# A change to a kernel

A Trainium2 kernel in raw Bass. Each change is traced through the code before it is run; then its result is given, and at the end why.

## The inputs

From the reference program:

~~~python
kernel_name = 'mk_flamingo_gated_d4_seqx_r8_5fb62d'
~~~

The reference program's inputs, by name, type and shape:

~~~text
x: float32 [4, 256, 256]
itok_BxS_13_99985: int32 [4, 256]
ctx_2048: float32 [4, 256, 256]
mask_Bx1xSxS_fk0: float32 [4, 1, 256, 256]
g_xattn: float32 [4]
g_ffn: float32 [4]
L0_ffn_gate_w: float32 [32, 256]
L0_ffn_Wg: float32 [32, 256, 96]
L0_ffn_Wu: float32 [32, 256, 96]
L0_ffn_Wd: float32 [32, 96, 256]
L0_ffn_cWg: float32 [16, 256, 128]
L0_ffn_cWu: float32 [16, 256, 128]
L0_ffn_cWd: float32 [16, 128, 256]
L1_xattn_Wq: float32 [256, 256]
L1_xattn_bq: float32 [256]
L1_xattn_Wkv: float32 [256, 512]
L1_xattn_bkv: float32 [512]
L1_xattn_Wp: float32 [256, 256]
L1_xattn_bp: float32 [256]
L1_ffn_gate_weight: float32 [128, 256]
L1_ffn_gate_up_proj: float32 [48, 192, 256]
L1_ffn_down_proj: float32 [48, 256, 96]
L1_ffn_old_to_new: int32 [128]
L2_xattn_Wq: float32 [256, 256]
L2_xattn_Wk: float32 [256, 256]
L2_xattn_Wv: float32 [256, 256]
L2_xattn_Wo: float32 [256, 256]
L2_xattn_gate: float32 [1, 32, 1, 1]
L2_ffn_gate_w: float32 [2, 256]
L2_ffn_w_gate: float32 [2, 1024, 256]
L2_ffn_w_up: float32 [2, 1024, 256]
L2_ffn_w_down: float32 [2, 256, 1024]
L3_ffn_w_gate: float32 [256, 8]
L3_ffn_w_gate_up: float32 [8, 256, 256]
L3_ffn_w_down: float32 [8, 128, 256]
L3_ffn_w_sh_gate_up: float32 [256, 1024]
L3_ffn_w_sh_down: float32 [512, 256]
~~~

## The kernel

This version passes the check below. Parts that the changes do not touch are left out, as marked.

~~~python
from contextlib import ExitStack
import numpy as np
import concourse.bass as bass
from concourse import mybir
F32 = mybir.dt.float32
# ... lines 6 to 11 stand in the diff
RMAX = bass.bass_isa.ReduceOp.max
P = 128
D = 256
KT = D // P
B, S = 4, 256
T = B * S
NT = T // P
HALF = 512
LAYERS = 8
FFN = {0: (0, 8), 1: (8, 40), 5: (48, 16), 7: (64, 12)}
BLOCKS = 76
SELECTED = [1]
SEL_BLOCKS = max(FFN[l][1] for l in SELECTED)
# ... lines 25 to 31 left out
ROUTER = {1: (0, 32, 4), 3: (32, 128, 8), 5: (160, 2, 1), 7: (162, 8, 2)}
ROUTER_COLS = 170
KEPT = 48
CAP = 96
INTER3 = 96
QUAD = 4
QUADS = KEPT // QUAD
CHUNKS = QUAD * CAP // P
QS = QUAD * CAP
# ... lines 41 to 46 left out
WS = 64.0
CS = 256.0
# ... lines 49 to 84 left out
ADAPTER_HEADS = (0, 2, 1, 3)
AMAX = 256.0
# ... lines 87 to 93 stand in the diff
            return ctx.enter_context(nc.sbuf_tensor(name, shape, dt))
        def sem(name):
            return ctx.enter_context(nc.semaphore(name))
        s2_all = ctx.enter_context(nc.psum_tensor("s2_all", [P, 6, 512], F32))
        bank = [s2_all[:, i, :] for i in range(6)]
        s2 = [s2_all[:, 2 * i:2 * i + 2, :].rearrange("p a k -> p (a k)") for i in range(S2_BUFS)]
        bank += [ctx.enter_context(nc.psum_tensor(f"bank{i}", [P, 512], F32)) for i in range(6, 8)]
        bank16 = [b[:, :].bitcast(F16) for b in bank]
# ... lines 102 to 106 left out
        c_hi = sb("c_hi", [P, KT, T], F16)
        c_lo = sb("c_lo", [P, KT, T], F16)
# ... lines 109 to 115 left out
        sel = sb("sel", [P, SEL_BLOCKS * P], F16)
        cwt = sb("cwt", [P, T], F16)
# ... lines 118 to 124 left out
        ident16 = sb("ident16", [P, P], F16)
        zeros16 = sb("zeros16", [P, HALF], F16)
# ... lines 127 to 133 left out
        rstd = sb("rstd", [P, NT])
        eps = sb("eps", [P, 1])
# ... lines 136 to 142 stand in the diff
        small = sb("small", [P, 8, P])
        region = sb("region", [P, 6 * NT * D])
# ... lines 145 to 186 left out
        ag = sb("ag", [P, 16 * T], F16)
# ... lines 188 to 210 left out
        ahl = region[:, 2 * R:2 * R + NT * NSPLIT * VC].bitcast(F16).rearrange("p (a t c) -> p a t c", a=2, t=NT)
        mask_sb = ffbuf[:, 0:2 * T].rearrange("p (b q k) -> p b q k", b=B, q=2)
        masked = ffbuf[:, 2 * T:3 * T].rearrange("p (s h k) -> p s h k", s=2, h=2)
        amax_f = small[:, 7, 8:16].rearrange("p (t h) -> p t h", t=2)
# ... lines 215 to 231 stand in the diff
               .rearrange("p (a c d) -> p a c d", a=2, c=CHUNKS) for b in range(2)]
        we_odd = region[:, 0:QUAD * EW].bitcast(F16).rearrange("p (a j n) -> p a j n", a=2, j=QUAD)
# ... lines 234 to 242 left out
        s_map = sem("s_map")
# ... lines 244 to 277 left out
        m_new = sem("m_new")
# ... lines 279 to 327 left out
        s3_w = sem("s3_w")
        s3_xh = sem("s3_xh")
# ... lines 330 to 338 stand in the diff
        s3_hid = sem("s3_hid")
        s3_hh = sem("s3_hh")
        s3_hl = sem("s3_hl")
        s3_y = sem("s3_y")
# ... lines 343 to 349 stand in the diff
        we_hi = sem("we_hi")
        we_lo = sem("we_lo")
        G = {}
# ... lines 353 to 364 left out
        def expert_of(l, blk):
            done = 0
# ... lines 367 to 378 left out
        def resident_part(n):
            name, k, c = resident[n]
            src, hi, lo, scale = {"c": (ctxf, c_hi, c_lo, CS), "aw": (awf, aw_hi, aw_lo, WS),
# ... lines 382 to 384 left out
        def _(sp):
# ... lines 386 to 388 left out
            sp.dma_start(ident[:, :], k_ident).then_inc(s_first, 16)
# ... lines 390 to 417 left out
            def turn_heads4(g, kind):
                s = g % 2
                src, dst = staging[kind][s], turned[s][kind]
                staged, done = ((a4_qst, a4_qt), (a4_kst, a4_kt), (a4_akst, a4_akt))[kind]
# ... lines 422 to 426 left out
                sp.dma_start(dst.rearrange("p (t q) -> p t q", t=NT), src.rearrange("p t h c -> p (t h c)"),
                             transpose=True).then_inc(done, 16)
# ... lines 429 to 459 left out
            def turn_chunks(q):
                for c in range(CHUNKS):
                    sp.wait_ge(s3_hot, q * CHUNKS + c + 1)
# ... lines 463 to 470 stand in the diff
                expert_load(e)
# ... lines 472 to 481 stand in the diff
            weight_blocks(first5 + 1, RUN_BLOCKS // RING)
            sp.wait_ge(ln_var, LAYERS + 1)
# ... lines 484 to 486 left out
        def _(pool):
            n_own = [0]
            def split(blk, j, l):
# ... lines 490 to 494 left out
                nc.gpsimd.tensor_tensor(lo, w, hi, ALU.subtract).then_inc(w_split, 1)
# ... lines 496 to 511 left out
            def experts3():
                for e in range(QUAD):
# ... lines 514 to 517 left out
                        pool.wait_ge(blk_done, 2 * (FFN[1][0] + FFN[1][1]))
                    nc.gpsimd.tensor_tensor(hi, w, ws_col[:, 0:1].broadcast_to([P, EW]), ALU.mult).then_inc(s_we, 1)
# ... lines 520 to 525 stand in the diff
                pool.wait_ge(a2_kv, 1)
                pool.wait_ge(a2_v16, 1)
                nc.gpsimd.memset(scratch[:, 2:3], 0.0).then_inc(G[2, "free"], 1)
                def stage(g, s, peeled):
                    c = bass.ds(g * 64, 64)
# ... lines 531 to 553 left out
            def attention4():
                def stage_keys(g, kind, part):
                    s, c = g % 2, slice(g * 32, g * 32 + 32)
                    dst, done = staging[kind][s], (None, a4_kst, a4_akst)[kind]
                    v = (None, kn, akn)[kind][:, :, c].rearrange("p t (h d) -> p t h d", h=HPG)
                    if part == 0:
                        if g > 1:
                            pool.wait_ge((None, a4_kt, a4_akt)[kind], 16 * (g - 1))
# ... lines 562 to 582 left out
                def adapter_values():
# ... lines 584 to 599 left out
                    nc.gpsimd.tensor_tensor(hl[1], part, hl[0], ALU.subtract).then_inc(a4_vst, 1)
                def low_part(n):
# ... lines 602 to 610 left out
                    nc.gpsimd.tensor_tensor(hl[:, HALF:2 * HALF], p, hl[:, 0:HALF], ALU.subtract).then_inc(a4_lo, 1)
# ... lines 612 to 629 left out
                pool.wait_ge(s3_w, 1)
                for a_ in range(2):
                    nc.gpsimd.memset(v9[:, a_, :, :].rearrange("p t (h c) -> p (t h) c", c=VC)[:, :, ones:VC], VS * (1 - a_))
# ... lines 633 to 639 stand in the diff
                n_pieces[0] += 6
# ... lines 641 to 670 left out
            for l in range(NLAYERS):
                if l == 5:
                    pool.wait_ge(s3_y, QUADS * CHUNKS)
# ... lines 674 to 685 left out
        def _(pe):
            def mm3(outp, pairs, first=True, last=True):
                steps = [(a, c) for a, b, c, d in pairs] + [(a, d) for a, b, c, d in pairs] + \
                        [(b, c) for a, b, c, d in pairs]
                for n, (lhs, rhs) in enumerate(steps):
                    m = nc.tensor.matmul(outp, lhs, rhs, start=(first and n == 0),
                                         stop=(last and n == len(steps) - 1), skip_group_check=True)
                return m
# ... lines 694 to 707 left out
            def router(l):
                c0, ne, _ = ROUTER[l]
                for i in range(NT):
                    pairs = [(*x_tile(i)[k], rw_hi[:, k, c0:c0 + ne], rw_lo[:, k, c0:c0 + ne]) for k in range(KT)]
                    m = mm3(bank[(6 if l in EXPERTS else 4) + i // 4][:, (i % 4) * P:(i % 4) * P + ne], pairs)
                m.then_inc(s_logit, 1)
            def transpose_weights(l):
# ... lines 715 to 721 stand in the diff
                    pe.wait_ge(m_old, h + 1)
                    for i in range(4 * h, 4 * h + 4):
                        m = nc.tensor.transpose(bank16[6 - 2 * h][:, i * P:(i + 1) * P], old3[:, 2, i, :], ident16[:, :])
                    m.then_inc(m_oldt, 1)
            def count_picks():
# ... lines 727 to 731 left out
                m.then_inc(m_new, 1)
# ... lines 733 to 745 left out
            def map_weights():
                pe.wait_ge(m_oldc, 3)
                for i in range(NT):
                    t = slice(i * P, (i + 1) * P)
                    c = slice(i * KEPT, (i + 1) * KEPT)
                    nc.tensor.matmul(bank[7][:, c], old3t[:, 0, t], o2n_map, start=True, stop=False)
                    m = nc.tensor.matmul(bank[7][:, c], old3t[:, 1, t], o2n_map, start=False, stop=True)
                m.then_inc(m_new, 1)
            def ffn(l):
# ... lines 755 to 769 left out
                def combine(it, k):
                    h = k % 2
                    pe.wait_ge(s_silu, it * UNITS + (k + 1))
                    c = it * (RING * P) + (k // 2 - first) * P
                    w = sel[:, c:c + P] if isinstance(c, int) else sel[:, bass.ds(c, P)]
                    nc.tensor.matmul(bank[2 * h + 2 - PRODUCTS[l]][:, :], w, cwt[:, h * HALF:(h + 1) * HALF],
                                     start=True, stop=True, skip_group_check=True).then_inc(s_cw, 1)
                def down(it, k):
                    s, h, d0 = k // 2, k % 2, PRODUCTS[l] * D
                    pe.wait_ge(s_hl, it * UNITS + (k + 1))
                    for t in range(4):
                        i = 4 * h + t
                        pair = (hid_hi[:, h, t * P:(t + 1) * P], hid_lo[:, h, t * P:(t + 1) * P],
# ... lines 783 to 790 left out
                for b in range(4, 8):
                    nc.tensor.matmul(bank[b][:, :], zeros16[:, 0:P], zeros16[:, :], start=True, stop=True,
                                     skip_group_check=True)
# ... lines 794 to 810 left out
                down(it1 - 1, UNITS - 1)
# ... lines 812 to 853 stand in the diff
                            sl = slice(j * CAP, (j + 1) * CAP)
                            pairs = []
                            for k in range(KT):
                                c = slice((2 * k + a) * INTER3, (2 * k + a + 1) * INTER3)
                                pairs.append((hi[:, c], lo[:, c], xe[q % 2][:, 0, k, sl], xe[q % 2][:, 1, k, sl]))
                            m = mm3(bank[a][0:INTER3, sl], pairs)
                    m.then_inc(s3_u, 1)
# ... lines 861 to 872 stand in the diff
                        m = nc.tensor.matmul(bank[4 + i // 2][:, (i % 2) * D:(i % 2 + 1) * D],
                                             hot_t[q % 2][:, c, i * P:(i + 1) * P], y16[q % 2][:, a, c, :],
                                             start=False, stop=False, skip_group_check=True)
                    return m
                def chunk_ready(q, c):
                    pe.wait_ge(s3_yl, CHUNKS * q + c + 1)
                    pe.wait_ge(s3_hot_t[q % 2], 16 * CHUNKS * (q // 2 + 1))
                def combine(q):
                    for c in range(CHUNKS):
                        chunk_ready(q, c)
                        for i in range(NT):
                            m = add_tile(q, c, i)
                    m.then_inc(s3_c, 1)
                def combine_last(q):
                    for c in range(CHUNKS):
                        chunk_ready(q, c)
                    for h in range(2):
# ... lines 890 to 913 stand in the diff
                halves = 2 * blocks
# ... lines 915 to 928 left out
                def down(n):
# ... lines 930 to 937 left out
                    for t in range(4):
                        i = 4 * h + t
                        pair = (hid_hi[:, h, t * P:(t + 1) * P], hid_lo[:, h, t * P:(t + 1) * P],
# ... lines 941 to 1055 left out
            def attention4():
# ... lines 1057 to 1060 left out
                def scores(n, k):
                    if n < L4_ALL:
                        g, u = n // L4_UNITS, n % L4_UNITS
                        s, i, pair = g % 2, u // 2, u % 2
# ... lines 1065 to 1087 left out
                def values(n):
                    g, u = n // L4_UNITS, n % L4_UNITS
                    s, i, pair = g % 2, u // 2, u % 2
# ... lines 1091 to 1119 left out
                def adapter_values(k, parts):
# ... lines 1121 to 1128 left out
                    for qt in parts:
# ... lines 1130 to 1132 left out
                        if whole(k):
                            for kt in range(2):
                                w = kt * S + qt * P
                                mm = nc.tensor.matmul(o, pa_t[n_whole(k) % PA_BUFS][:, w:w + P],
                                                      av_w[:, 2 * b + kt, vw], start=(kt == 0), stop=(kt == 1),
                                                      skip_group_check=True)
# ... lines 1139 to 1161 left out
            def fp8_gemm():
                for h in range(2):
# ... lines 1164 to 1171 left out
                    for i in range(4 * h, 4 * h + 4):
                        b = i // 2
                        for k in range(KT):
                            m = nc.tensor.matmul(bank[i][:, k * D:(k + 1) * D], xt_hi[:, k, i * P:(i + 1) * P],
                                                 cq6[:, k, b * D:(b + 1) * D], start=True, stop=True,
                                                 skip_group_check=True)
# ... lines 1178 to 1203 left out
        def _(act):
# ... lines 1205 to 1218 left out
            def ffn(l):
# ... lines 1220 to 1236 left out
                nc.scalar.activation(cwt[:, :], bank16[6], ACT.Copy).then_inc(s_cwt, 1)
# ... lines 1238 to 1245 left out
            def ffn_out(l):
                first, blocks = FFN[l]
                halves = 2 * blocks
                def gate(n):
# ... lines 1250 to 1253 left out
                    nc.scalar.activation(silu[:, h, :], bank[2 * h][:, :], ACT.Silu, scale=XW).then_inc(s_silu, 1)
                def hidden(n):
# ... lines 1256 to 1259 left out
                    nc.scalar.activation(hid_hi[:, h, :], hid[:, h, :], ACT.Copy).then_inc(s_hh, 1)
# ... lines 1261 to 1263 left out
                for n in range(halves):
# ... lines 1265 to 1269 left out
                    if l == 0 and n < UNITS:
                        if n == 0:
                            act.wait_ge(s_const, 16 * LOADS)
                        src, hi, lo, scale = resident_part(n)
                        nc.scalar.activation(hi, src, ACT.Copy, scale=scale).then_inc(s_setup_act, 1)
            def tokens3():
# ... lines 1276 to 1287 stand in the diff
                        if q > 1:
# ... lines 1289 to 1295 stand in the diff
                m.then_inc(m_oldc, 1)
                for q in range(QUADS):
                    act.wait_ge(s3_u, q + 1)
                    if q > 1:
                        act.wait_ge(s3_hid, q - 1)
                    nc.scalar.activation(silu3[q % 2], bank[0][0:INTER3, 0:QS], ACT.Silu, scale=XW).then_inc(s3_silu, 1)
                    act.wait_ge(s3_hid, q + 1)
                    if q > 1:
                        act.wait_ge(s3_y, CHUNKS * (q - 1))
# ... lines 1305 to 1311 stand in the diff
                        if c == 2:
# ... lines 1313 to 1320 stand in the diff
                    k, c = b // 2, slice((b % 2) * HALF, (b % 2 + 1) * HALF)
                    nc.scalar.activation(xt_hi[:, k, c], bank[b][:, :], ACT.Identity,
                                         scale=small[:, 3, 64 + k:65 + k] if l == 2 else CS).then_inc(G[l, "oh"], 1)
            def context4(first, end):
                for u in range(first, end):
                    n, b = u // 4, u % 4
                    act.wait_ge(a4_c, u + 1)
                    nc.scalar.activation((akn, avn)[n][:, 2 * b:2 * b + 2, :].rearrange("p t d -> p (t d)"),
                                         bank[CTX_BANKS[u]][:, :], ACT.Copy, scale=CW * (KS, 1.0)[n]).then_inc(a4_ce, 1)
            def context2():
                for b in range(4):
                    act.wait_ge(a2_k, b + 1)
                    nc.scalar.activation(kraw[:, 2 * b:2 * b + 2, :].rearrange("p t d -> p (t d)"), bank[b][:, :],
                                         ACT.Copy, scale=CW).then_inc(a2_ke, 1)
                for b in range(4):
                    act.wait_ge(a2_v, b + 1)
                    c, h = b // 2, b % 2
                    nc.scalar.activation(vt[:, c, h * HALF:(h + 1) * HALF], bank[b][:, :], ACT.Identity,
                                         bias=bias_v[:, c:c + 1], scale=CW).then_inc(a2_vt, 1)
            def attention2():
# ... lines 1341 to 1346 left out
                def copy_group(g, s, n):
                    act.wait_ge(G[2, "tp"], g * 2 + (n + 1))
                    nc.scalar.activation(turned[s][n], bank16[7], ACT.Copy).then_inc(G[2, "te"], 1)
                for n in range(2):
                    copy_group(0, 0, n)
                for n in range(L2_ALL):
# ... lines 1353 to 1357 left out
                    nc.scalar.activation(p2[n % P2_BUFS], s2[n % S2_BUFS], ACT.Exp,
                                         bias=small[:, 1, s * L2_UNITS + v:s * L2_UNITS + v + 1],
                                         scale=scale_g[s][:, 0, i, h:h + 1],
# ... lines 1361 to 1365 left out
            def attention4():
# ... lines 1367 to 1405 left out
                for n in range(L4_ALL + ADAPTER_LAG):
# ... lines 1407 to 1418 left out
                    if n < L4_ALL and act_casts(n):
# ... lines 1420 to 1422 left out
                        nc.scalar.activation(p4_hl[n % HL_BUFS][:, 0:HALF], p4[n % P4_BUFS].rearrange("p h k -> p (h k)"),
                                             ACT.Copy).then_inc(a4_hia, 1)
# ... lines 1425 to 1435 left out
            def selector_load(l):
                first, blocks = FFN[l]
                act.dma_start(sel[:, 0:blocks * P], k_sel[:, first * P:(first + blocks) * P]).then_inc(s_sel, 16)
            for l in range(NLAYERS):
# ... lines 1440 to 1449 left out
                if l == 3:
                    act.wait_ge(ln_xn, 3 * NT + 1)
                    act.dma_start(o2n_r, o2n_row.partition_broadcast(P)).then_inc(s_map, 16)
# ... lines 1453 to 1460 stand in the diff
                    tokens3()
                    for h in range(2):
                        act.wait_ge(m_oldt, h + 1)
                        c = slice(h * HALF, (h + 1) * HALF)
                        nc.scalar.activation(old3t[:, 2, c], bank16[6 - 2 * h][:, c], ACT.Copy).then_inc(m_oldc, 1)
# ... lines 1466 to 1483 left out
        def _(dve):
            n_own = [0]
            def link(ins):
                n_own[0] += 1
                ins.then_inc(s_v, 1)
                dve.wait_ge(s_v, n_own[0])
# ... lines 1490 to 1525 left out
            def router(l, part):
# ... lines 1527 to 1541 left out
                if part == 0:
                    link(nc.vector.memset(logits[:, :, pad:pad + 8], BIG))
# ... lines 1544 to 1550 stand in the diff
                    link(nc.vector.tensor_scalar(o2n_map, iota, o2n_f, None, ALU.is_equal))
# ... lines 1552 to 1600 left out
                if part == 3 and l == 1:
                    pair = weights[:, :, 0:32].rearrange("p t (c g) -> p t c g", g=2)
                    link(nc.vector.tensor_tensor(weights[:, :, 32:48], pair[:, :, :, 0], pair[:, :, :, 1], ALU.add))
                    link(nc.vector.tensor_scalar(weights[:, :, 32:48], weights[:, :, 32:48], SMALL, None, ALU.mult))
            def tokens3():
                nc.vector.tensor_scalar(g3[:, :], g_tanh[:, 3:4], 1.0 / YS, None, ALU.mult)
                dve.wait_ge(s3_xh, 1)
                nc.vector.scalar_tensor_tensor(out=x16[1], in0=xn[:, :, :], scalar=XS, in1=x16[0], op0=ALU.mult,
                                               op1=ALU.subtract).then_inc(s3_x, 1)
            def count_keys():
                dve.wait_ge(m_new, 1)
# ... lines 1612 to 1615 left out
                link(nc.vector.scalar_tensor_tensor(out=key3, in0=bank[5][:, 0:NT * KEPT].rearrange("p (t e) -> p t e", t=NT),
                                                    scalar=1.0, in1=key3, op0=ALU.add, op1=ALU.mult))
            def new_weights():
# ... lines 1619 to 1642 stand in the diff
                def weights_low(q):
                    for e in range(QUAD * q, QUAD * (q + 1)):
                        hi, lo = expert_weights(e)
                        dve.wait_ge(we_hi, e - QUAD + 1)
# ... lines 1647 to 1696 stand in the diff
                                                           in1=xb, op0=ALU.mult, op1=ALU.add)
                    link(m)
                    measure(4, 4 * h, 4 * h + 4)
            def ffn(l):
# ... lines 1701 to 1705 left out
                nc.vector.tensor_tensor(wsplit[:, :, 64:P], weights[:, :, :], wsplit[:, :, 0:64],
                                        ALU.subtract).then_inc(s_ws, 1)
                def unit(it, k, fresh):
# ... lines 1709 to 1718 left out
                    nc.vector.tensor_tensor(hid_lo[:, h, :], hid[:, h, :], hid_hi[:, h, :], ALU.subtract).then_inc(s_hl, 1)
# ... lines 1720 to 1735 left out
            def ffn_out(l):
# ... lines 1737 to 1765 left out
                def low_part(n):
                    src, hi, lo, scale = resident_part(n)
# ... lines 1768 to 1815 left out
            def context2(k):
                sv, rv, svs = small[:, 3, 0:2], small[:, 3, 2:4], small[:, 3, 64:66]
                heads = kn.rearrange("p t (h d) -> p (t h) d", d=L2_DIM)
                step, inv = small[:, 5, :], small[:, 6, :]
# ... lines 1820 to 1848 left out
            def attention2():
                heads = kn.rearrange("p t (h d) -> p (t h) d", d=L2_DIM)
                step = small[:, 5, :].unsqueeze(2).broadcast_to([P, NT * L2_HEADS, L2_DIM])
# ... lines 1852 to 1863 left out
                step, inv = small[:, 4, :], small[:, 6, :]
# ... lines 1865 to 1903 left out
            def attention4():
# ... lines 1905 to 1960 left out
                def normalise(g, half):
                    def step(ins, n):
# ... lines 1963 to 2092 left out
def selector():
    sel = np.zeros((P, BLOCKS * P), np.float16)
    def put(l, rows):
        c = FFN[l][0] * P + np.arange(len(rows))
        sel[rows, c] = 1.0
# ... lines 2098 to 2110 left out
def kernel(**inputs):
# ... lines 2112 to 2121 left out
        return np.concatenate([cols(gate), down if up is None else cols(up), down], axis=2)
# ... lines 2123 to 2149 left out
    arrays = {
# ... lines 2151 to 2164 left out
        "k_sel": selector(),
        "k_rope": rope_tables(),
        "k_ident": np.eye(P, dtype=np.float32),
        "k_ident16": np.eye(P, dtype=np.float16),
        "k_tri": np.concatenate([np.triu(np.ones((P, P)), 1), np.ones((P, P))], axis=1).astype(np.float16),
# ... lines 2170 to 2175 stand in the diff
    for name, v in arrays.items():
        v = np.ascontiguousarray(v)
        feed[f"in_{name}"] = v
        args.append(nc.dram_tensor(f"in_{name}", v.shape, mybir.dt.from_np(v.dtype), kind="ExternalInput").ap())
    out = nc.dram_tensor("out_x", (P, NT, D), F32, kind="ExternalOutput").ap()
# ... lines 2181 to 2184 left out
~~~

## The check

Each version is built for the chip and then run in the instruction-level simulator with its race detector on. The run must end, and the outputs must be finite and agree with the reference within bounds. A version can fail by a data race, a semaphore race, a deadlock, NaN or inf, wrong values, a read of memory that it has not written, or a refusal by the build. The simulator fills memory that was never written with NaN and refuses most reads of bytes that still belong to an earlier tile. The race detector takes semaphore waits and drains, with what follows from them, as order. Queue order serves between TensorE's matmuls and transposes, except in the row-tile case below; on another engine it does not order a compute instruction's write after an earlier compute instruction's read, whatever the distance. It also counts as data races, when nothing orders them, two engines on one PSUM bank and 32-partition quadrant, reads included; two matmuls from different row tiles of one tiling mode into one bank and quadrant; and two Pool instructions in which different Q7 cores both read or both write the same 16 partitions, the cores being counted from each operand's start partition. A wait on an engine's compute instruction covers its earlier compute instructions. Most reads of SBUF or PSUM bytes last written under another tensor's name are refused, padding included.

## Change 1, to the kernel above

~~~diff
--- before.py
+++ after.py
@@ -6,6 +6,7 @@
 F16 = mybir.dt.float16
 I16 = mybir.dt.int16
 I32 = mybir.dt.int32
+U32 = mybir.dt.uint32
 ALU = mybir.AluOpType
 ACT = mybir.ActivationFunctionType
 AX = mybir.AxisListType
@@ -87,7 +88,7 @@
 AW_COLS = {"l2q": 0, "l2k": 256, "l2v": 512, "l2p": 768, "l4q": 1024, "l4k": 1280, "l4v": 1536, "l4o": 1792}
 AWN = 2048
 def build(nc, w_blocks, w_experts, w_router, w_attn, x_in, ctxt, tok_ids, mask, g_all, l2_bias_rows, l2_bias_v,
-          l4_gate, o2n_col, o2n_row, k_sel, k_rope, k_ident, k_ident16, k_tri, k_iota, k_slot, k_pick, out):
+          l4_gate, o2n_col, o2n_row, k_sel, k_rope, k_ident, k_ident16, k_tri, k_iota, k_slot, k_pick, k_token, out):
     ctx = ExitStack()
     with ctx:
         def sb(name, shape, dt=F32):
@@ -136,7 +137,7 @@
         ws_col = sb("ws_col", [P, 1])
         scratch = sb("scratch", [P, 3])
         weights = sb("weights", [P, NT, 64])
-        wsplit = sb("wsplit", [P, NT, P], F16)
+        wsplit = sb("wsplit", [P, NT, 3 * 64], F16)
         ids_i = sb("ids_i", [P, NT], I32)
         ids = sb("ids", [P, NT])
         id_ge = sb("id_ge", [P, 3, NT])
@@ -215,17 +216,22 @@
         scales = small[:, 4:6, :].rearrange("p a (t h) -> p a t h", t=NT)
         scale_g = [small[:, 6, s * 64:(s + 1) * 64].rearrange("p (a t h) -> p a t h", a=2, t=NT)
                    for s in range(2)]
-        slot_no = sb("slot_no", [P, CAP])
+        slot_no = cwt[:, 2 * NT * KEPT:2 * NT * KEPT + 2 * CAP].bitcast(F32)
+        token = sb("token", [P, 1])
         pick3 = sb("pick3", [P, CHUNKS, 2])
-        w_slot = sb("w_slot", [P, 2, CHUNKS])
+        w_slot = sb("w_slot", [P, 4, CHUNKS])
+        slot_idx = sb("slot_idx", [P, 2, CHUNKS], U32)
         w_pair = sb("w_pair", [P, CHUNKS, 2])
         g3 = sb("g3", [P, 1])
         key3 = cwt[:, 0:2 * NT * KEPT].bitcast(F32).rearrange("p (t e) -> p t e", t=NT)
-        x16 = [sel[:, a * NT * D:(a + 1) * NT * D].rearrange("p (t d) -> p t d", t=NT) for a in range(2)]
-        hot = [ag[:, 3 * b * T:3 * (b + 1) * T].rearrange("p (c t s) -> p c t s", c=CHUNKS, t=NT) for b in range(2)]
-        hot_t = [ag[:, (6 + 3 * b) * T:(9 + 3 * b) * T].rearrange("p (c t) -> p c t", c=CHUNKS) for b in range(2)]
-        xe = [ag[:, 12 * T + 4 * b * QS:12 * T + 4 * (b + 1) * QS].rearrange("p (a k s) -> p a k s", a=2, k=KT)
-              for b in range(2)]
+        x16 = [c[:, :, :].rearrange("p k t -> p (k t)").rearrange("p (t d) -> p t d", t=NT) for c in (c_hi, c_lo)]
+        rows = nc.dram_tensor("rows", (T, 2 * D), F16, kind="Internal").ap()
+        hot = [ag[:, 3 * b * T:3 * (b + 1) * T].rearrange("p (c t s) -> p c t s", c=CHUNKS, t=NT) for b in range(3)]
+        hot_t = [ag[:, (9 + 3 * b) * T:(12 + 3 * b) * T].rearrange("p (c t) -> p c t", c=CHUNKS) for b in range(2)]
+        xe = [sel[:, 4 * b * QS:4 * (b + 1) * QS].rearrange("p (a k s) -> p a k s", a=2, k=KT) for b in range(2)]
+        o = 8 * QS
+        x_rows = [sel[:, o + n * 2 * D:o + (n + 1) * 2 * D] for n in range(4)] + \
+                 [ag[:, 15 * T + n * 2 * D:15 * T + (n + 1) * 2 * D] for n in range(2)]
         silu3 = [ffbuf[0:INTER3, b * QS:(b + 1) * QS] for b in range(2)]
         hid3 = [ffbuf[0:INTER3, (2 + b) * QS:(3 + b) * QS] for b in range(2)]
         y16 = [ffbuf[:, 4 * QS + b * CHUNKS * D:4 * QS + (b + 1) * CHUNKS * D].bitcast(F16)
@@ -330,9 +336,11 @@
         s3_x = sem("s3_x")
         s3_hot = sem("s3_hot")
         s3_hot_t = [sem(f"s3_hot_t{b}") for b in range(2)]
-        s3_g = sem("s3_g")
-        s3_gh = sem("s3_gh")
-        s3_gl = sem("s3_gl")
+        s3_table = sem("s3_table")
+        s3_rows = sem("s3_rows")
+        s3_slot = sem("s3_slot")
+        s3_idx = sem("s3_idx")
+        s3_xe = sem("s3_xe")
         s3_ws = sem("s3_ws")
         s3_u = sem("s3_u")
         s3_silu = sem("s3_silu")
@@ -343,7 +351,6 @@
         s3_yh = sem("s3_yh")
         s3_yl = sem("s3_yl")
         s3_c = sem("s3_c")
-        s3_half = sem("s3_half")
         we_land = [sem(f"we_land{j}") for j in range(QUAD)]
         we_first = sem("we_first")
         s_we = sem("s_we")
@@ -463,8 +470,21 @@
                     if q > 1:
                         sp.wait_ge(s3_c, q - 1)
                     sp.dma_start(hot_t[q % 2][:, c, :].rearrange("p (k t) -> p k t", k=NT),
-                                 hot[q % 2][:, c, :, :].rearrange("p t s -> p (t s)"),
+                                 hot[q % 3][:, c, :, :].rearrange("p t s -> p (t s)"),
                                  transpose=True).then_inc(s3_hot_t[q % 2], 16)
+            def write_rows():
+                for a, done in enumerate((s3_xh, s3_x)):
+                    sp.wait_ge(done, 1)
+                    sp.dma_start(rows.rearrange("(t p) (a d) -> a p t d", p=P, a=2)[a], x16[a]).then_inc(s3_table, 16)
+            def turn_rows(q):
+                sp.wait_ge(s3_rows, 16 * CHUNKS * (q + 1))
+                if q > 1:
+                    sp.wait_ge(s3_u, q - 1)
+                if q:
+                    sp.wait_ge(s3_xe, 16 * CHUNKS * q)
+                for c in range(CHUNKS):
+                    sp.dma_start(xe[q % 2][:, :, :, c * P:(c + 1) * P].rearrange("p a k s -> p (a k) s"),
+                                 x_rows[q % 2 * CHUNKS + c], transpose=True).then_inc(s3_xe, 16)
             first5 = FFN[5][0] // RING
             weight_blocks(1, first5)
             for e in range(QUAD):
@@ -472,10 +492,15 @@
             turn_probabilities2()
             for e in range(QUAD, 2 * QUAD):
                 expert_load(e)
+            write_rows()
+            for q in range(2):
+                turn_rows(q)
             for q in range(QUADS):
                 turn_chunks(q)
                 for e in range(QUAD * (q + 2), min(QUAD * (q + 3), KEPT)):
                     expert_load(e)
+                if q + 2 < QUADS:
+                    turn_rows(q + 2)
             sp.wait_ge(we_lo, KEPT - QUAD)
             weight_blocks(first5, first5 + 1)
             turn_probabilities4()
@@ -520,6 +545,19 @@
                     nc.gpsimd.tensor_scalar(w, w, WS, None, ALU.mult).then_inc(s_we, 1)
                     pool.wait_ge(s_we, 2 * e + 2)
                     nc.gpsimd.tensor_tensor(lo, w, hi, ALU.subtract).then_inc(we_first, 1)
+                for q in range(QUADS):
+                    pool.wait_ge(s3_idx, q + 1)
+                    if q:
+                        pool.wait_ge(s3_rows, 16 * CHUNKS * q)
+                    else:
+                        pool.wait_ge(s3_table, 32)
+                    if q > 1:
+                        pool.wait_ge(s3_xe, 16 * CHUNKS * (q - 1))
+                    for c in range(CHUNKS):
+                        nc.gpsimd.indirect_dma_start(
+                            out=x_rows[q % 2 * CHUNKS + c], out_offset=None, in_=rows,
+                            in_offset=bass.IndirectOffsetOnAxis(ap=slot_idx[:, q % 2, c:c + 1], axis=0)
+                        ).then_inc(s3_rows, 16)
             def carry_wait(c):
                 nc.gpsimd.tensor_tensor(scratch[:, c:c + 1], ws_col[:, :], ws_col[:, :], ALU.mult)
             def attention2():
@@ -633,7 +671,7 @@
                     nc.gpsimd.memset(ahl[:, a_, :, :].rearrange("p t (h c) -> p (t h) c", c=VC)[:, :, ones:VC], 1.0 - a_)
                 nc.gpsimd.memset(av_w[:, :, :].rearrange("p t (g c) -> p (t g) c", c=VC)[:, :, ones:VC], 1.0)
                 adapter_values()
-                pool.wait_ge(s3_c, QUADS)
+                pool.wait_ge(s3_c, QUADS + 1)
                 for s in range(2):
                     for kind in range(3):
                         nc.gpsimd.memset(staging[kind][s][:, :, :, 24:32], 0.0).then_inc(a4_piece, 1)
@@ -715,7 +753,7 @@
                 f = SELECTED.index(l)
                 pe.wait_ge(s_ws, f + 1)
                 for i in range(NT):
-                    m = nc.tensor.transpose(bank16[6][:, i * P:(i + 1) * P], wsplit[:, i, :], ident16[:, :])
+                    m = nc.tensor.transpose(bank16[6][:, i * P:(i + 1) * P], wsplit[:, i, 0:P], ident16[:, :])
                 m.then_inc(s_cwt_ps, 1)
             def turn_picks():
                 for h in range(2):
@@ -812,42 +850,22 @@
             def experts3():
                 turn_picks()
                 count_picks()
-                pe.wait_ge(s3_x, 1)
-                def slot_weights(q):
+                def slots(q, b, o, a0, a1):
                     for c in range(CHUNKS):
                         e = QUAD * q + c
-                        o = QS + 4 * CHUNKS * (q % 2) + 4 * c
+                        c0 = o + 2 * (a1 - a0) * c
                         for i in range(NT):
-                            w = wsplit[:, i, :].rearrange("p (a e) -> p a e", a=2)[:, :, e:e + 2]
-                            m = nc.tensor.matmul(bank[2][:, o:o + 4], hot[q % 2][:, c, i, :], w,
-                                                 start=False, stop=(i == NT - 1), skip_group_check=True)
+                            w = wsplit[:, i, :].rearrange("p (a e) -> p a e", a=3)[:, a0:a1, e:e + 2]
+                            m = nc.tensor.matmul(bank[b][:, c0:c0 + 2 * (a1 - a0)], hot[q % 3][:, c, i, :], w,
+                                                 start=(i == 0), stop=(i == NT - 1), skip_group_check=True)
                     return m
-                def gather(q):
-                    v = hot[q % 2]
-                    if q > 1:
-                        pe.wait_ge(s3_ws, q)
-                    for k in range(KT):
-                        if q:
-                            pe.wait_ge(s3_gl, 2 * (q - 1) + k + 1)
-                        if k == 0:
-                            pe.wait_ge(s3_hot, CHUNKS * (q + 1))
-                        for i in range(NT):
-                            for a in range(2):
-                                m = nc.tensor.matmul(bank[2 + k][:, 0:QS], x16[a][:, i, k * P:(k + 1) * P], v[:, :, i, :],
-                                                     start=(i + a == 0), stop=(i + a == NT), skip_group_check=True)
-                        if k == 0 and q:
-                            if q == 1:
-                                pe.wait_ge(s3_w, 1)
-                                slot_weights(0)
-                            m = slot_weights(q)
-                        m.then_inc(s3_g, 1)
                 def gate_up(q):
-                    pe.wait_ge(s3_gl, 2 * q + 2)
+                    pe.wait_ge(s3_xe, 16 * CHUNKS * (q + 1))
                     if q:
-                        pe.wait_ge(s3_yl, CHUNKS * q)
                         pe.wait_ge(we_lo, QUAD * q)
                     else:
                         pe.wait_ge(we_first, QUAD)
+                        pe.wait_ge(s3_idx, 2)
                     for a in range(2):
                         for j in range(QUAD):
                             hi, lo = expert_weights(QUAD * q + j)
@@ -861,12 +879,16 @@
                 def down(q):
                     pe.wait_ge(s3_hl, q + 1)
                     for c in (0, 2, 1):
+                        if q == 0 and c == 0:
+                            pe.wait_ge(s3_idx, 3)
+                        if q == 0 and c == 1:
+                            pe.wait_ge(s3_ws, 1)
                         for j, s0, s1 in DOWN_PIECES[c]:
                             hi, lo = expert_weights(QUAD * q + j)
                             sl = slice(c * P + s0, c * P + s1)
                             pair = (hid_hi[0:INTER3, q % 2, sl], hid_lo[0:INTER3, q % 2, sl],
                                     hi[0:INTER3, EW - D:EW], lo[0:INTER3, EW - D:EW])
-                            m = mm3(bank[c % 2][s0:s1, (c // 2) * D:(c // 2 + 1) * D], [pair])
+                            m = mm3(bank[2 + c % 2][s0:s1, (c // 2) * D:(c // 2 + 1) * D], [pair])
                         m.then_inc(s3_y, 1)
                 def add_tile(q, c, i):
                     for a in range(2):
@@ -890,24 +912,35 @@
                         for i in range(4 * h, 4 * h + 4):
                             for c in range(CHUNKS):
                                 m = add_tile(q, c, i)
-                        m.then_inc(s3_half, 1)
-                    nc.tensor.matmul(bank[0][:, 0:1], zeros16[:, 0:P], zeros16[:, 0:1], start=True, stop=True,
-                                     skip_group_check=True).then_inc(s3_c, 1)
-                gather(0)
+                        m.then_inc(s3_c, 1)
+                for q in range(2):
+                    pe.wait_ge(s3_hot, CHUNKS * (q + 1))
+                    slots(q, q, QS, 2, 3).then_inc(s3_slot, 1)
                 turn_weights()
+                map_weights()
                 for q in range(QUADS):
+                    if q:
+                        pe.wait_ge(s3_hid, q)
+                        if q > 1:
+                            pe.wait_ge(s3_ws, q + 2)
+                        if q + 2 < QUADS:
+                            pe.wait_ge(s3_hot, CHUNKS * (q + 3))
+                            slots(q + 2, q % 2, QS, 0, 3)
+                        if q == 1:
+                            slots(1, 1, QS + 6 * CHUNKS, 0, 2)
+                            slots(2, 1, QS + 10 * CHUNKS, 0, 2)
                     gate_up(q)
                     if q == 0:
-                        map_weights()
-                    if q + 1 < QUADS:
-                        gather(q + 1)
-                    if q == 0:
+                        pe.wait_ge(s3_w, 1)
+                        slots(0, 3, 0, 0, 2)
+                        pe.wait_ge(s3_hot, CHUNKS * 3)
+                        slots(2, 2, 0, 2, 3).then_inc(s3_slot, 1)
                         for b in range(4, 8):
                             nc.tensor.matmul(bank[b][:, :], zeros16[:, 0:P], zeros16[:, :], start=True, stop=True,
                                              skip_group_check=True)
+                    else:
+                        combine(q - 1)
                     down(q)
-                    if q:
-                        combine(q - 1)
                 combine_last(QUADS - 1)
             def ffn_out(l):
                 first, blocks = FFN[l]
@@ -1276,12 +1309,6 @@
                 act.wait_ge(ln_xn, 4 * NT)
                 nc.scalar.activation(x16[0], xn[:, :, :], ACT.Copy, scale=XS).then_inc(s3_xh, 1)
             def experts3():
-                def gather_high(q):
-                    for k in range(KT):
-                        act.wait_ge(s3_g, 2 * q + k + 1)
-                        if q > 1:
-                            act.wait_ge(s3_u, q - 1)
-                        nc.scalar.activation(xe[q % 2][:, 0, k, :], bank[2 + k][:, 0:QS], ACT.Copy).then_inc(s3_gh, 1)
                 def weights_high(q):
                     for e in range(QUAD * q, QUAD * (q + 1)):
                         act.wait_ge(we_land[e % QUAD], 16 * (q + 1))
@@ -1289,7 +1316,6 @@
                             act.wait_ge(s3_y, CHUNKS * (q - 1))
                         nc.scalar.activation(expert_weights(e)[0], w_in[:, e % QUAD, 0:EW], ACT.Copy, scale=WS
                                              ).then_inc(we_hi, 1)
-                gather_high(0)
                 act.wait_ge(m_oldt, 3)
                 for a in range(2):
                     m = nc.scalar.activation(old3t[:, a, :], bank16[4 + 2 * a], ACT.Copy)
@@ -1305,7 +1331,6 @@
                     nc.scalar.activation(hid_hi[0:INTER3, q % 2, 0:QS], hid3[q % 2], ACT.Copy).then_inc(s3_hh, 1)
                     if q + 1 < QUADS:
                         weights_high(q + 1)
-                        gather_high(q + 1)
                     for c in range(CHUNKS):
                         act.wait_ge(s3_y, CHUNKS * q + (2, 3, 3)[c])
                         act.wait_ge(s3_ws, q + 1)
@@ -1313,8 +1338,8 @@
                             act.wait_ge(s3_yl, CHUNKS * q + 1)
                         if q > 1:
                             act.wait_ge(s3_c, q - 1)
-                        nc.scalar.activation(y16[q % 2][:, 0, c, :], bank[c % 2][:, (c // 2) * D:(c // 2 + 1) * D], ACT.Copy,
-                                             scale=w_slot[:, q % 2, c:c + 1]).then_inc(s3_yh, 1)
+                        nc.scalar.activation(y16[q % 2][:, 0, c, :], bank[2 + c % 2][:, (c // 2) * D:(c // 2 + 1) * D],
+                                             ACT.Copy, scale=w_slot[:, q % 4, c:c + 1]).then_inc(s3_yh, 1)
             def output_projection(l):
                 for b in range(4):
                     act.wait_ge(G[l, "ot"], b + 1)
@@ -1453,8 +1478,9 @@
                     act.dma_start(o2n_c, o2n_col).then_inc(s_map, 16)
                     act.dma_start(iota, k_iota.partition_broadcast(P)).then_inc(s_map, 16)
                     act.dma_start(tri, k_tri).then_inc(s_map, 16)
-                    act.dma_start(slot_no[:, :], k_slot.partition_broadcast(P)).then_inc(s_map, 16)
+                    act.dma_start(slot_no, k_slot.partition_broadcast(P)).then_inc(s_map, 16)
                     act.dma_start(pick3[:, :, :], k_pick).then_inc(s_map, 16)
+                    act.dma_start(token[:, :], k_token).then_inc(s_map, 16)
                 if l in XT_ORDER:
                     transpose_xn(l)
                 if l == 3:
@@ -1544,7 +1570,7 @@
                     if pad > ne:
                         link(nc.vector.memset(logits[:, :, ne:pad], -BIG))
                 if part == 0 and l == 3:
-                    dve.wait_ge(s_map, 16 * 6)
+                    dve.wait_ge(s_map, 16 * 7)
                     link(nc.vector.tensor_copy(drop, o2n_r))
                     link(nc.vector.tensor_scalar(drop, drop, -1.0, -BIG, ALU.is_equal, ALU.mult))
                     link(nc.vector.tensor_copy(o2n_f, o2n_c))
@@ -1619,24 +1645,18 @@
                 link(nc.vector.tensor_copy(old3[:, 0, :, :], expo[:, :, :]))
                 nc.vector.tensor_tensor(old3[:, 1, :, :], expo[:, :, :], old3[:, 0, :, :], ALU.subtract).then_inc(m_old, 1)
             def experts3():
-                def gather_low(q):
-                    for k in range(KT):
-                        dve.wait_ge(s3_gh, 2 * q + k + 1)
-                        nc.vector.tensor_tensor(xe[q % 2][:, 1, k, :], bank[2 + k][:, 0:QS], xe[q % 2][:, 0, k, :],
-                                                ALU.subtract).then_inc(s3_gl, 1)
-                        if k == 0 and q:
-                            if q == 1:
-                                slot_weights(0)
-                                dve.wait_ge(s3_ws, 1)
-                            slot_weights(q)
-                def slot_weights(q):
-                    o = QS + 4 * CHUNKS * (q % 2)
-                    w = bank[2][:, o:o + 4 * CHUNKS].rearrange("p (c a e) -> p c a e", c=CHUNKS, a=2)
-                    link(nc.vector.tensor_tensor(w_pair[:, :, :], w[:, :, 0, :], pick3[:, :, :], ALU.mult))
-                    link(nc.vector.tensor_reduce(w_slot[:, q % 2, :], w_pair[:, :, :], AX.X, ALU.add))
-                    link(nc.vector.tensor_tensor(w_pair[:, :, :], w[:, :, 1, :], pick3[:, :, :], ALU.mult))
+                def slot_rows(q, b, o, step):
+                    idx = bank[b][:, o:o + step * CHUNKS].rearrange("p (c e) -> p c e", e=step)[:, :, step - 2]
+                    nc.vector.tensor_copy(slot_idx[:, q % 2, :], idx).then_inc(s3_idx, 1)
+                def slot_weights(q, b, o, step):
+                    w = bank[b][:, o:o + step * CHUNKS].rearrange("p (c e) -> p c e", e=step)
+                    if q:
+                        dve.wait_ge(s3_ws, q)
+                    link(nc.vector.tensor_tensor(w_pair[:, :, :], w[:, :, 0:2], pick3[:, :, :], ALU.mult))
+                    link(nc.vector.tensor_reduce(w_slot[:, q % 4, :], w_pair[:, :, :], AX.X, ALU.add))
+                    link(nc.vector.tensor_tensor(w_pair[:, :, :], w[:, :, 2:4], pick3[:, :, :], ALU.mult))
                     for e in range(2):
-                        ins = nc.vector.tensor_tensor(w_slot[:, q % 2, :], w_slot[:, q % 2, :], w_pair[:, :, e], ALU.add)
+                        ins = nc.vector.tensor_tensor(w_slot[:, q % 4, :], w_slot[:, q % 4, :], w_pair[:, :, e], ALU.add)
                         if e == 0:
                             link(ins)
                     ins.then_inc(s3_ws, 1)
@@ -1647,50 +1667,67 @@
                         nc.vector.scalar_tensor_tensor(out=lo, in0=w_in[:, e % QUAD, 0:EW], scalar=WS, in1=hi, op0=ALU.mult,
                                                        op1=ALU.subtract).then_inc(we_lo, 1)
                 def one_hot(q):
-                    if q > 1:
-                        dve.wait_ge(s3_g, 2 * (q - 1))
-                        dve.wait_ge(s3_hot_t[q % 2], 16 * CHUNKS * (q // 2))
+                    if q > 2:
+                        dve.wait_ge(s3_hot_t[(q - 3) % 2], 16 * CHUNKS * ((q - 3) // 2 + 1))
                     for c in range(CHUNKS):
                         split_at = CAP - 32 * c
                         for e, s0, s1, n0 in ((c, 0, split_at, 32 * c), (c + 1, split_at, P, 0)):
                             n = s1 - s0
                             m = nc.vector.tensor_tensor(
-                                hot[q % 2][:, c, :, s0:s1],
+                                hot[q % 3][:, c, :, s0:s1],
                                 key3[:, :, QUAD * q + e:QUAD * q + e + 1].broadcast_to([P, NT, n]),
                                 slot_no[:, n0:n0 + n].unsqueeze(1).broadcast_to([P, NT, n]), ALU.is_equal)
                         m.then_inc(s3_hot, 1)
+                for t in range(NT):
+                    m = nc.vector.tensor_scalar(wsplit[:, t, 2 * 64:3 * 64], zeros16[:, 0:64], token[:, 0:1], float(P * t),
+                                                ALU.add, ALU.add)
+                link(m)
                 one_hot(0)
+                dve.wait_ge(s3_slot, 1)
+                slot_rows(0, 0, QS, 2)
                 router(3, 3)
+                one_hot(1)
+                dve.wait_ge(s3_slot, 2)
+                slot_rows(1, 1, QS, 2)
                 new_weights()
-                gather_low(0)
-                one_hot(1)
+                one_hot(2)
+                dve.wait_ge(m_new, 2)
+                new_w = bank[7][:, 0:NT * KEPT].rearrange("p (t e) -> p t e", t=NT)
+                link(nc.vector.tensor_copy(wsplit[:, :, 0:KEPT], new_w))
+                nc.vector.tensor_tensor(wsplit[:, :, 64:64 + KEPT], new_w, wsplit[:, :, 0:KEPT],
+                                        ALU.subtract).then_inc(s3_w, 1)
                 for q in range(QUADS):
-                    if q == 0:
-                        dve.wait_ge(m_new, 2)
-                        new_w = bank[7][:, 0:NT * KEPT].rearrange("p (t e) -> p t e", t=NT)
-                        link(nc.vector.tensor_copy(wsplit[:, :, 0:KEPT], new_w))
-                        nc.vector.tensor_tensor(wsplit[:, :, 64:64 + KEPT], new_w, wsplit[:, :, 0:KEPT],
-                                                ALU.subtract).then_inc(s3_w, 1)
                     dve.wait_ge(s3_silu, q + 1)
                     if q > 1:
                         dve.wait_ge(s3_hh, q - 1)
                     nc.vector.scalar_tensor_tensor(out=hid3[q % 2], in0=bank[1][0:INTER3, 0:QS], scalar=XW * HS,
                                                    in1=silu3[q % 2], op0=ALU.mult, op1=ALU.mult).then_inc(s3_hid, 1)
+                    if q and q + 2 < QUADS:
+                        slot_rows(q + 2, q % 2, QS, 6)
                     dve.wait_ge(s3_hh, q + 1)
                     nc.vector.tensor_tensor(hid_lo[0:INTER3, q % 2, 0:QS], hid3[q % 2], hid_hi[0:INTER3, q % 2, 0:QS],
                                             ALU.subtract).then_inc(s3_hl, 1)
+                    if q == 0:
+                        dve.wait_ge(s3_slot, 3)
+                        slot_rows(2, 2, 0, 2)
+                        slot_weights(0, 3, 0, 4)
+                    if q == 1:
+                        for n in (1, 2):
+                            slot_weights(n, 1, QS + (2 + 4 * n) * CHUNKS, 4)
+                    if q and q + 2 < QUADS:
+                        slot_weights(q + 2, q % 2, QS, 6)
                     if q + 1 < QUADS:
                         weights_low(q + 1)
-                        gather_low(q + 1)
                     for c in range(CHUNKS):
                         dve.wait_ge(s3_yh, CHUNKS * q + c + 1)
-                        nc.vector.scalar_tensor_tensor(out=y16[q % 2][:, 1, c, :], in0=bank[c % 2][:, (c // 2) * D:(c // 2 + 1) * D],
-                                                       scalar=w_slot[:, q % 2, c:c + 1], in1=y16[q % 2][:, 0, c, :],
+                        nc.vector.scalar_tensor_tensor(out=y16[q % 2][:, 1, c, :],
+                                                       in0=bank[2 + c % 2][:, (c // 2) * D:(c // 2 + 1) * D],
+                                                       scalar=w_slot[:, q % 4, c:c + 1], in1=y16[q % 2][:, 0, c, :],
                                                        op0=ALU.mult, op1=ALU.subtract).then_inc(s3_yl, 1)
-                    if q + 2 < QUADS:
-                        one_hot(q + 2)
+                    if q + 3 < QUADS:
+                        one_hot(q + 3)
                 for h in range(2):
-                    dve.wait_ge(s3_half, h + 1)
+                    dve.wait_ge(s3_c, QUADS + h)
                     for b in (2 * h, 2 * h + 1):
                         xb = x[:, 2 * b:2 * b + 2, :].rearrange("p t d -> p (t d)")
                         m = nc.vector.scalar_tensor_tensor(out=xb, in0=bank[4 + b][:, :], scalar=g3[:, 0:1],
@@ -2170,6 +2207,7 @@
         "k_iota": np.arange(KEPT, dtype=np.float32),
         "k_slot": np.arange(1, CAP + 1, dtype=np.float32),
         "k_pick": slot_experts(),
+        "k_token": np.arange(P, dtype=np.float32).reshape(P, 1),
     }
     nc = _bacc.Bacc("TRN2", target_bir_lowering=False, num_devices=1)
     feed, args = {}, []
~~~

### Trace

1. The hunks in order.
- Dtype and arguments: `U32` and `k_token` are added.
- `wsplit`: grows to three 64-column blocks.
- Buffers: `slot_no` becomes a view of `cwt`. New are `token`, `slot_idx` and the DRAM tensor `rows`. `w_slot` gets 4 slots. `x16` moves to `c_hi`/`c_lo`, `hot` gets 3 buffers, and `xe` and `x_rows` go into `sel` and the end of `ag`.
- Semaphores: `s3_g`, `s3_gh`, `s3_gl` and `s3_half` go. `s3_table`, `s3_rows`, `s3_slot`, `s3_idx` and `s3_xe` come.
- SP: `write_rows` and `turn_rows` are added.
- Pool: 36 indirect gathers are added, and the wait becomes `s3_c >= QUADS + 1`.
- PE: `gather` goes, and `slot_weights` is replaced by `slots`. Down moves to banks 2/3, the main loop is reordered, and `combine_last` increments `s3_c` twice.
- ACT: `gather_high` goes, and y is read from banks 2/3.
- DVE: `slot_rows` is added, `slot_weights` is rewritten, `gather_low` goes, and the loop is reordered.
- Host: `k_token` is fed.

2. Extents. `key3` takes `cwt` 0:768 and `slot_no` takes 768:960, inside T=1024. `sel` has 40*128=5120 columns. `xe` uses 8*384=3072 and four `x_rows` use 2048, which makes 5120. `ag` has 9T for `hot`, 6T for `hot_t` and 2*512 for two rows, which makes 16T. All fit, `sel` and `ag` exactly.

3. Row table. `write_rows` waits for `s3_xh` and issues a DMA into `rows`, then waits for `s3_x` and issues the second. Row t*128+p holds high then low halves. Pool waits `s3_table` 32, the full count of both. The index is a sum of a one-hot column times a token number of at most 1023, which fp16 holds exactly. Could an empty slot index out of bounds? Its sum is 0, so row 0 is fetched and later weighted by 0. This closes.

4. Whether `c_hi`/`c_lo` still hold context that layer 4 needs depends on the call site of `context4`, which is left out. The call site of Pool's `experts3` relative to `attention2` is left out too. Neither is guessed at.

5. DMA semaphores. `turn_rows(q)` adds 48 to `s3_xe` and first waits `s3_xe` 48q, so no partial counts mix. Pool waits `s3_rows` 48q before it issues quad q. The Trainium skill's DMA page says that two DMAs in flight on one semaphore can fill a wait early. Here every threshold on `s3_rows` and `s3_xe` is the full total of whole quads, and the next quad's DMAs are issued only after that total. `s3_hot_t[(q-3)%2]` could also receive quad q-1, but `turn_chunks(q-1)` waits `s3_c >= q-2`. That means `combine(q-3)` ran, and it had itself waited for the full quad q-3 count. This closes.

6. Start-up. DVE runs `one_hot(0)` (`s3_hot` 3). PE `slots(0)` gives `s3_slot` 1, and `slot_rows(0)` gives `s3_idx` 1. The same for quad 1 gives 6, 2, 2. `new_weights` feeds `turn_weights`, ACT raises `m_oldc` to 3, and `map_weights` raises `m_new` to 2. DVE then fills `wsplit` and raises `s3_w`. Pool's gathers raise `s3_rows` to 48, and `turn_rows(0)` raises `s3_xe` to 48, which lets `gate_up(0)` start. No cycle appears in the printed lines.

7. Banks, first trip. `slots(0, 3, 0, 0, 2)` writes bank 3 and `slots(2, 2, 0, 2, 3)` writes bank 2. `down(0)` waits `s3_idx` 3 before it writes bank 2 and `s3_ws` 1 before bank 3. DVE meets both after `s3_hl` 1, which it issues before those reads, so `down(0)` is not in a cycle. For q≥1, `combine(q-1)` waits `s3_yl` up to 3q before `down(q)` reuses banks 2/3. This closes the removed `s3_yl` wait.

8. Banks 0/1. At PE q=1 the weight columns start at 384+18=402 and 384+30=414. DVE reads QS+(2+4n)*3, which is 402 for n=1 and 414 for n=2. They match. `slot_idx` slot 0 is rewritten by `slot_rows(2)` after `s3_silu` 1, which follows `gate_up(0)` and its `s3_xe` 48, so gather 0 has ended.

9. Do the `s3_ws` thresholds on PE match the increments? The wait is:
```
if q > 1:
    pe.wait_ge(s3_ws, q + 2)
```
inside `for q in range(QUADS)`, with QUADS = 48//4 = 12. The increment is `ins.then_inc(s3_ws, 1)`, placed after the two-trip `for e` loop, so there is one per call. The line `dve.wait_ge(s3_ws, q)` at the head of `slot_weights(q)` agrees with one per call.
- DVE trip 0: `slot_weights(0)`, count 1.
- DVE trip 1: n=1 and 2, count 3. Then `slot_weights(3)`, count 4.
- DVE trip 2: `slot_weights(4)`, count 5.
- DVE trip 5: `slot_weights(7)`, count 8.
- DVE trip 9: `slot_weights(11)`, count 12.
- DVE trips 10 and 11: `q + 2 < QUADS` is false, no increment.

On PE, q=2 needs 4 (trip 1 gives it), q=6 needs 8 (trip 5) and q=10 needs 12 (trip 9). q=11 needs 13.

10. Can anything printed supply the thirteenth? ACT only waits, `s3_ws >= q + 1`, at most 12. PE never increments it. The similar name `s_ws` belongs to layer 1 and is a different semaphore. `link` increments `s_v`. The guard on the wait is only `q > 1`; the `q + 2 < QUADS` test comes after it and covers only the `s3_hot` wait and the `slots` call. So PE stops at q=11 before `gate_up(11)`.

11. Consequences. `s3_u` stays at 11. ACT waits `s3_u >= 12` and DVE waits `s3_silu >= 12`. `combine(10)` and `combine_last` are never issued, so Pool's wait for `s3_c` 13 does not pass either. No engine can move PE on.

12. Remaining places. `s3_c` would total 11 + 2 = 13, and DVE's `QUADS + h` asks for 12 and 13, consistent. `one_hot(q+3)` overwrites `hot[q % 3]` after the last `slots(q)`: for q=0 that is before `s3_slot` 3, and for q=1 before `gate_up(1)`. SP's transpose of it is covered by `s3_hot_t`. Last-trip `s3_hot` for `slots(11)` at q=9 asks 36, which is what twelve `one_hot` calls give. These close.

13. Weighing. The printed lines show no earlier race or bad value. The unseen call sites in step 4 remain open. The wait for 13 against 12 increments holds on every schedule, so the forecast is that layer 3 hangs in its last quad.

Verdict before the run: it deadlocks (chance of passing: 3 in 100).

### Result

The version deadlocked.

~~~text
DeadlockException: Deadlock detected!
simulate(): machine quiescent with 17 timeline(s) still parked — deadlock:
  core 0 I-15177: parked on SemWait { wait: SyncWait { sync_type: semaphore, id: 211, ant_name: Some("s3_u"), wait_mode: sem_ge_imm, wait_value: Some(12), wait_reg: None }, receive_overhead_ns: 4 }
  core 0 I-1717: parked on SemWait { wait: SyncWait { sync_type: semaphore, id: 162, ant_name: Some("a4_gate"), wait_mode: sem_ge_imm, wait_value: Some(1), wait_reg: None }, receive_overhead_ns: 35 }
  core 0 I-18594: parked on SemWait { wait: SyncWait { sync_type: semaphore, id: 212, ant_name: Some("s3_silu"), wait_mode: sem_ge_imm, wait_value: Some(12), wait_reg: None }, receive_overhead_ns: 11 }
[cut]
~~~

## Trying a fix

Steps 9 to 11 found this. The message, cut after three timelines, shows `s3_u` parked at 12 (the wait before `silu3`) and `s3_silu` parked at 12 (the wait before `hid3`), as step 11 has them. `a4_gate` is likely downstream. The repair caps the threshold and keeps trip 10's wait for 12.

~~~diff
--- before.py
+++ after.py
@@ -923,5 +923,5 @@
                         pe.wait_ge(s3_hid, q)
                         if q > 1:
-                            pe.wait_ge(s3_ws, q + 2)
+                            pe.wait_ge(s3_ws, min(q + 2, QUADS))
                         if q + 2 < QUADS:
                             pe.wait_ge(s3_hot, CHUNKS * (q + 3))
~~~

Trips 2 to 10 keep their thresholds, so `gate_up(q)` still follows the read of bank `(q + 1) % 2` by `slot_weights(q + 1)`. Trip 11 now asks 12, which DVE trip 9 supplies, and `s3_c` can reach 13. The risk is what the hang hid: the tail of layer 3, and later layers that may still need `c_hi`, `c_lo`, `sel` or `ag`, whose call sites are left out. A pass is more likely than not. Chance of passing: 88 in 100.

The patched version passed the check.

The run confirms that trip 11 can go on with 12 and that the tail of layer 3 and the later layers pass the check; the patched version was not run on a chip. The patch cures the fault and gives up neither an overlap nor a part of the change. The wait in trip 11 repeats trip 10's threshold and so adds no order. The printed lines show no other place to mend.

## Why change 1 failed

The rule comes from the code and its counts: a wait above the total of all increments never passes. The Trainium skill's page on debugging hangs names an unsatisfiable semaphore wait as a usual cause, so a chip would hang too (not run).

Before the change, `gather(q)` waited with `pe.wait_ge(s3_ws, q)`, which asked for 11 at most, below the total of one increment per quad.

The trace in hindsight. The forecast was right. Steps 9 and 10 decided it, and both hold on recount. Step 11 named two of the three waits that the message prints, `s3_u` and `s3_silu`; it did not name `a4_gate`, and the message as cut does not show PE's own wait on `s3_ws`. The `s3_c` total in step 12 also holds. Step 4 left the use of `c_hi`/`c_lo` and Pool's call sites open as left-out lines; the patched version, which differs in one line, settles both for the check.

To carry over. When a loop's wait threshold is an offset of the trip number, count all increments of that semaphore and compare the last trip's threshold with the total, above all where the producer stops trips earlier under its own guard.
